# A change to a kernel

A Trainium2 kernel in raw Bass. Each change is traced through the code before it is run; then its result is given, and at the end why.

## The inputs

From the reference program:

~~~python
kernel_name = 'mk_macaron_d2_jaxref_r4_4a4f8f'
~~~

The reference program's inputs, by name, type and shape:

~~~text
L0_attn_x: float32 [8, 512, 256]
L0_attn_Wq: float32 [256, 256]
L0_attn_bq: float32 [256]
L0_attn_Wk: float32 [256, 256]
L0_attn_bk: float32 [256]
L0_attn_Wv: float32 [256, 256]
L0_attn_bv: float32 [256]
L0_attn_Wo: float32 [256, 256]
L0_attn_bo: float32 [256]
L0_attn_gamma: float32 [256]
L0_attn_beta: float32 [256]
L0_ffn_w_freq_real: float32 [256, 256]
L0_ffn_w_freq_imag: float32 [256, 256]
L0_ffn_bias: float32 [256]
L1_attn_w_in: float32 [256, 1024]
L1_attn_conv_w: float32 [512, 1, 4]
L1_attn_conv_b: float32 [512]
L1_attn_w_xproj: float32 [512, 32]
L1_attn_w_dt: float32 [512, 512]
L1_attn_b_dt: float32 [512]
L1_attn_A_log: float32 [512, 16]
L1_attn_D: float32 [512]
L1_attn_w_out: float32 [512, 256]
L1_attn_ln_g: float32 [256]
L1_attn_ln_b: float32 [256]
L1_ffn_gate_w: float32 [8, 256]
L1_ffn_gate_b: float32 [8]
L1_ffn_w0: float32 [8, 512, 256]
L1_ffn_b0: float32 [8, 512]
L1_ffn_w1: float32 [8, 512, 256]
L1_ffn_b1: float32 [8, 512]
L1_ffn_w2: float32 [8, 256, 512]
L1_ffn_b2: float32 [8, 256]
~~~

## The kernel

This version passes the check below. Parts that the changes do not touch are left out, as marked.

~~~python
from contextlib import ExitStack
import numpy as np
import concourse.bass as bass
# ... lines 4 to 9 stand in the diff
P = 128
NB, S, D = 8, 512, 256
TT = S // P
DC = D // P
H, DH = 16, 16
HG = 4
NG = H // HG
DI, NS, KC = 512, 16, 4
IC = DI // P
# ... lines 19 to 27 stand in the diff
    nc.all_engine_barrier(sems_to_clear=range(numbers[0], numbers[-1] + 1))
def linker(engine, sem):
    count = [0]
    def link(instruction):
        count[0] += 1
        instruction.then_inc(sem, 1)
        engine.wait_ge(sem, count[0])
# ... lines 35 to 60 stand in the diff
            last = nc.tensor.transpose(banks[c][:, q * P:(q + 1) * P], src[:, q, c * P:(c + 1) * P], ident[:, :])
        last.then_inc(done, 1)
def pe_project_tokens(nc, banks, lhs_t, weights, chunks, done):
    for q in range(TT):
# ... lines 65 to 67 left out
        if q % 2:
            last.then_inc(done, 1)
def mixer_matrix(nc, cos_d, sin_d, ncos_d, wr_d, wi_d, mix_d):
    with ExitStack() as ctx:
        sb = lambda n, s, t: ctx.enter_context(nc.sbuf_tensor(n, s, t))
        pb = lambda n: ctx.enter_context(nc.psum_tensor(n, [P, DC, D], F32))
# ... lines 74 to 77 left out
        with nc.Block() as block:
            @block.sync
            def _(sp):
                for dst, src in ((cos, cos_d), (sin, sin_d), (ncos, ncos_d), (wr, wr_d), (wi, wi_d)):
                    sp.dma_start(dst[:, :, :], src.rearrange("(c p) n -> p c n", p=P)).then_inc(t["mix_loaded"], 16)
                sp.wait_ge(t["mix_copied"], 1)
                sp.dma_start(mix_d.rearrange("(c p) n -> p c n", p=P), mix[:, :, :]).then_inc(t["mix_stored"], 16)
                sp.wait_ge(t["mix_stored"], 16)
            @block.tensor
            def _(pe):
# ... lines 88 to 103 left out
            def _(dve):
                for i, (dst, src) in enumerate(((pt, pt_ps), (nqt, nqt_ps))):
                    dve.wait_ge(t["parts_done"], i + 1)
                    nc.vector.tensor_copy(dst[:, :, :], src[:, :, :]).then_inc(t["parts_copied"], 1)
                dve.wait_ge(t["mix_done"], 1)
                nc.vector.tensor_scalar(mix[:, :, :], mix_ps[:, :, :], 0.5 / D, None, ALU.mult).then_inc(t["mix_copied"], 1)
        end_turn(nc, t)
def attention_stage(nc, x_d, x_out_d, w, tag="att"):
    with ExitStack() as ctx:
        sb = lambda n, s, t: ctx.enter_context(nc.sbuf_tensor(f"{tag}_{n}", s, t))
        pb = lambda n, s: ctx.enter_context(nc.psum_tensor(f"{tag}_{n}", s, F32))
        ident = sb("ident", [P, P], F32)
        pos = sb("pos", [P, TT, D], F32)
        mix, wq, wk, wv, wo = [sb(n, [P, DC, D], F32) for n in ("mix", "wq", "wk", "wv", "wo")]
        rows = {n: sb(n, [P, D], F32) for n in ("half_bias", "bv", "bo", "gamma", "beta")}
        bqc, bkc = sb("bqc", [P, DC], F32), sb("bkc", [P, DC], F32)
        ln = ln_buffers(sb)
        x0, xn, x0b, x1, h, hb, x1b, x2, x2b, o_tok = [
            sb(n, [P, TT, D], F32) for n in ("x0", "xn", "x0b", "x1", "h", "hb", "x1b", "x2", "x2b", "o_tok")]
        x_t = sb("x_t", [P, DC, S], F32)
# ... lines 124 to 139 left out
        setup = semaphores(nc, ctx, ["a_loaded", "pool_filled", "dve_filled"])
        loads = [(ident[:, :], w["ident"]), (pos[:, :, :], token_major(w["pos"]))]
# ... lines 142 to 146 left out
        with nc.Block() as block:
            @block.sync
            def _(sp):
                for dst, src in loads:
                    sp.dma_start(dst, src).then_inc(setup["a_loaded"], 16)
                sp.wait_ge(setup["a_loaded"], 16 * len(loads))
            @block.gpsimd
            def _(pool):
# ... lines 155 to 157 left out
                nc.gpsimd.memset(v_aug[:, :, :, 16:17], 1.0).then_inc(setup["pool_filled"], 1)
                pool.wait_ge(setup["pool_filled"], 3)
            @block.vector
            def _(dve):
                nc.vector.memset(k_st[96:98, :, :], 1.0).then_inc(setup["dve_filled"], 1)
                dve.wait_ge(setup["a_loaded"], 16 * len(loads))
                nc.vector.tensor_scalar(rows["half_bias"][:, :], rows["half_bias"][:, :], 0.5, None,
                                        ALU.mult).then_inc(setup["dve_filled"], 1)
        end_turn(nc, setup)
        t = semaphores(nc, ctx, ["x_loaded", "x_stored", "dve_step", "act_step", "pool_step", "var_ready", "rstd_ready",
# ... lines 168 to 174 stand in the diff
        q_piece, k_piece = (0, 0, 1, 1, 0, 2), (0, 1, 0, 1, 2, 0)
        with nc.Fori(0, NB) as b:
            with nc.Block() as block:
                @block.sync
                def _(sp):
                    sp.dma_start(x0[:, :, :], token_major(x_d[bass.ds(b * S, S), :])).then_inc(t["x_loaded"], 16)
                    ready = (t["hi_ready"], t["mid_ready"], t["lo_ready"])
                    for part in range(3):
                        sp.wait_ge(ready[part], 2)
# ... lines 184 to 196 left out
                def _(pool):
# ... lines 198 to 208 left out
                def _(act):
# ... lines 210 to 215 left out
                    for i in range(2 * DC):
                        act.wait_ge(t["qk_done"], i + 1)
                        bias = (bqc if i < DC else bkc)[:, i % DC:i % DC + 1]
# ... lines 219 to 252 left out
                    nc.vector.tensor_tensor(h[:, :, :], h[:, :, :], pos[:, :, :], ALU.add).then_inc(t["norm_ready"], 1)
# ... lines 254 to 404 left out
def mamba_stage(nc, x_d, x_out_d, w, tag="mamba"):
    with ExitStack() as ctx:
        sb = lambda n, s, t: ctx.enter_context(nc.sbuf_tensor(f"{tag}_{n}", s, t))
        pb = lambda n, s: ctx.enter_context(nc.psum_tensor(f"{tag}_{n}", s, F32))
        ident = sb("ident", [P, P], F32)
# ... lines 410 to 415 left out
        ln = ln_buffers(sb)
        x0, xm, xs, out = [sb(n, [P, TT, D], F32) for n in ("m_x0", "m_xm", "m_xs", "m_out")]
        x_t = sb("m_xt", [P, DC, S], F32)
# ... lines 419 to 426 left out
        setup = semaphores(nc, ctx, ["m_loaded", "pool_filled", "dve_filled", "act_filled"])
        loads = [(ident[:, :], w["ident"]), (pick[:, :, :], w["pick"]),
# ... lines 429 to 435 left out
        with nc.Block() as block:
            @block.sync
            def _(sp):
                for dst, src in loads:
                    sp.dma_start(dst, src).then_inc(setup["m_loaded"], 16)
                sp.wait_ge(setup["m_loaded"], 16 * len(loads))
            @block.gpsimd
            def _(pool):
                nc.gpsimd.memset(ln["neghalf"][:, :], -0.5).then_inc(setup["pool_filled"], 1)
                nc.gpsimd.memset(xpad[:, :, 0:KC - 1], 0.0).then_inc(setup["pool_filled"], 1)
                nc.gpsimd.memset(decay[:, :, :, 0:1], 0.0).then_inc(setup["pool_filled"], 1)
            @block.scalar
            def _(act):
                act.wait_ge(setup["m_loaded"], 16 * len(loads))
                nc.scalar.activation(a_neg[:, :, :], a_neg[:, :, :], ACT.Exp).then_inc(setup["act_filled"], 1)
            @block.vector
            def _(dve):
                dve.wait_ge(setup["act_filled"], 1)
                nc.vector.tensor_scalar(a_neg[:, :, :], a_neg[:, :, :], -1.0, None, ALU.mult).then_inc(setup["dve_filled"], 1)
        end_turn(nc, setup)
# ... lines 456 to 462 stand in the diff
            return one.rearrange("p (a s) -> p a s", a=1).broadcast_to([P, IC, S])
        def flat(x):
            return x.rearrange("p c s -> p (c s)")
        with nc.Fori(0, NB) as b:
            with nc.Block() as block:
                @block.sync
                def _(sp):
                    sp.dma_start(x0[:, :, :], token_major(x_d[bass.ds(b * S, S), :])).then_inc(t["x_loaded"], 16)
                    sp.wait_ge(t["out_ready"], 1)
                    sp.dma_start(token_major(x_out_d[bass.ds(b * S, S), :]), out[:, :, :]).then_inc(t["x_stored"], 16)
                    sp.wait_ge(t["x_stored"], 16)
                @block.gpsimd
                def _(pool):
# ... lines 476 to 487 left out
                def _(act):
# ... lines 489 to 528 left out
                    nc.vector.tensor_tensor(out[:, :, :], out[:, :, :], row(ln_b), ALU.add).then_inc(t["norm_ready"], 1)
# ... lines 530 to 571 left out
                    nc.vector.tensor_tensor(flat(yv[:, :, :]), flat(yv[:, :, :]), flat(zs[:, :, :]), ALU.mult).then_inc(t["y_ready"], 1)
# ... lines 573 to 579 left out
                def _(pe):
# ... lines 581 to 607 left out
                    for n in range(NS):
                        pe.wait_ge(t["read_ready"], n + 1)
                        if n + 2 < NS:
                            spread(n + 2)
                        for i in range(IC):
                            last = nc.tensor.matmul(banks["ya"][i], ident[:, :], read[:, n % 2, i, :], start=(n == 0), stop=(n == NS - 1))
                        last.then_inc(t["sum_done"], 1)
# ... lines 615 to 791 stand in the diff
    ang = 2 * np.pi * idx / D
    pos = np.arange(S, dtype=np.float32)[:, None]
    div = np.exp(np.arange(0, D, 2, dtype=np.float32) * np.float32(-np.log(10000.0) / D))
    pe = np.zeros((S, D), np.float32)
# ... lines 796 to 800 left out
    for part in range(3):
        pick[32 * part + np.arange(2 * NS), np.arange(2 * NS)] = 1.0
    pick = pick.astype(mybir.dt.np(BF16))
    out = {
# ... lines 805 to 812 left out
        "w_in": f("L1_attn_w_in"), "w_dt": f("L1_attn_w_dt"), "w_out": f("L1_attn_w_out"),
        "w_xproj3": np.concatenate([f("L1_attn_w_xproj")] * 3, axis=1),
        "ln_g": f("L1_attn_ln_g"), "ln_b": f("L1_attn_ln_b"),
        "conv_w": f("L1_attn_conv_w").reshape(IC, P, KC).transpose(1, 0, 2),
# ... lines 817 to 837 stand in the diff
    arrays = {"in_" + k: v for k, v in lay_out(**inputs).items()}
    arrays["in_x"] = np.ascontiguousarray(np.asarray(inputs["L0_attn_x"]).reshape(NB * S, D))
    nc = bacc.Bacc("TRN2", target_bir_lowering=False, num_devices=1)
    w = {k[3:]: nc.dram_tensor(k, a.shape, mybir.dt.from_np(a.dtype), kind="ExternalInput").ap() for k, a in arrays.items()}
    out_d = nc.dram_tensor("out_rows", (NB * S, D), F32, kind="ExternalOutput").ap()
# ... lines 843 to 845 left out
~~~

## The check

Each version is built for the chip and then run in the instruction-level simulator with its race detector on. The run must end, and the outputs must be finite and agree with the reference within bounds. A version can fail by a data race, a semaphore race, a deadlock, NaN or inf, wrong values, a read of memory that it has not written, or a refusal by the build. The simulator fills memory that was never written with NaN and refuses most reads of bytes that still belong to an earlier tile. The race detector takes semaphore waits and drains, with what follows from them, as order. Queue order serves between TensorE's matmuls and transposes, except in the row-tile case below; on another engine it does not order a compute instruction's write after an earlier compute instruction's read, whatever the distance. It also counts as data races, when nothing orders them, two engines on one PSUM bank and 32-partition quadrant, reads included; two matmuls from different row tiles of one tiling mode into one bank and quadrant; and two Pool instructions in which different Q7 cores both read or both write the same 16 partitions, the cores being counted from each operand's start partition. A wait on an engine's compute instruction covers its earlier compute instructions. Most reads of SBUF or PSUM bytes last written under another tensor's name are refused, padding included.

## Change 1, to the kernel above

~~~diff
--- before.py
+++ after.py
@@ -4,6 +4,7 @@
 from concourse import mybir
 F32 = mybir.dt.float32
 BF16 = mybir.dt.bfloat16
+I32 = mybir.dt.int32
 ALU = mybir.AluOpType
 ACT = mybir.ActivationFunctionType
 AX = mybir.AxisListType
@@ -19,9 +20,15 @@
 E, HID = 8, 512
 HC = HID // P
 EPS = 1e-5
+NT = NB * TT
+NTILE = 72
+TILES = 12
+FIRST_SEMAPHORE = 100
+SOFTWARE = 5
 NPIECE = 6
-def semaphores(nc, ctx, names):
-    return {n: ctx.enter_context(nc.semaphore(n)) for n in names}
+def semaphores(nc, ctx, names, after=None, software=0):
+    first = max(s.num for s in after.values()) + 1 if after else FIRST_SEMAPHORE + SOFTWARE - software
+    return {n: ctx.enter_context(nc.semaphore(n, num=first + i)) for i, n in enumerate(names)}
 def end_turn(nc, sems):
     numbers = sorted(s.num for s in sems.values())
     assert numbers == list(range(numbers[0], numbers[-1] + 1))
@@ -35,26 +42,26 @@
     return link
 def token_major(dram_rows):
     return dram_rows.rearrange("(q p) d -> p q d", p=P)
-def dve_layernorm(nc, dve, link, src, dst, ln, var_ready, rstd_ready, turn):
-    for q in range(TT):
+def dve_layernorm(nc, dve, link, src, dst, ln, var_ready, rstd_ready, turn, tiles=TT):
+    for q in range(tiles):
         last = nc.vector.bn_stats(ln["stats"][:, q, :], src[:, q, :])
     link(last)
-    for q in range(TT):
+    for q in range(tiles):
         last = nc.vector.bn_aggr(ln["mv"][:, q, :], ln["stats"][:, q, :])
     link(last)
     nc.vector.tensor_scalar(ln["vareps"][:, :], ln["mv"][:, :, 1], EPS, None, ALU.add).then_inc(var_ready, 1)
     dve.wait_ge(rstd_ready, turn)
-    for q in range(TT):
+    for q in range(tiles):
         last = nc.vector.tensor_scalar(dst[:, q, :], src[:, q, :], ln["mv"][:, q, 0:1],
                                        ln["rstd"][:, q:q + 1], ALU.subtract, ALU.mult)
     return last
 def pool_rstd(nc, pool, ln, var_ready, rstd_ready, turn):
     pool.wait_ge(var_ready, turn)
     nc.gpsimd.tensor_tensor(ln["rstd"][:, :], ln["vareps"][:, :], ln["neghalf"][:, :], ALU.pow).then_inc(rstd_ready, 1)
-def ln_buffers(sb):
-    return {"stats": sb("ln_stats", [P, TT, 6], F32), "mv": sb("ln_mv", [P, TT, 2], F32),
-            "vareps": sb("ln_vareps", [P, TT], F32), "rstd": sb("ln_rstd", [P, TT], F32),
-            "neghalf": sb("ln_neghalf", [P, TT], F32)}
+def ln_buffers(sb, tiles=TT):
+    return {"stats": sb("ln_stats", [P, tiles, 6], F32), "mv": sb("ln_mv", [P, tiles, 2], F32),
+            "vareps": sb("ln_vareps", [P, tiles], F32), "rstd": sb("ln_rstd", [P, tiles], F32),
+            "neghalf": sb("ln_neghalf", [P, tiles], F32)}
 def pe_transpose_tokens(nc, banks, src, ident, done):
     for c in range(DC):
         for q in range(TT):
@@ -168,7 +175,7 @@
                            "biased", "norm_ready", "tr_done", "xt_ready", "tok_done", "tok_used",
                            "qk_done", "q_in", "k_in", "hi_ready", "mid_ready", "lo_ready", "stacked",
                            "v_done", "v_ready", "sc_done", "sc_used", "negmax_ready", "nmt_done", "nm_ready", *(f"nm_placed{g}" for g in range(NG)),
-                           "st_done", "probs_ready", "pv_done", "ot_ready", "otr_done", "o_ready"])
+                           "st_done", "probs_ready", "pv_done", "ot_ready", "otr_done", "o_ready"], after=setup)
         nm_placed = [t["nm_placed0"], t["nm_placed1"], t["nm_placed2"], t["nm_placed3"]]
         def bc(row):
             return row[:, :].rearrange("p (a d) -> p a d", a=1).broadcast_to([P, TT, D])
@@ -456,7 +463,7 @@
         t = semaphores(nc, ctx, ["x_loaded", "x_stored", "dve_step", "act_step", "var_ready", "rstd_ready", "norm_ready", "sum_ready",
                            "tr_done", "xt_ready", "in_done", "in_used", "conv_ready", "xb_ready", "xd_done", "bc_ready",
                            "dt_done", "u_ready", "abs_ready", "ln_ready", "dtx_ready", "b_done", "c_done", "b_ready",
-                           "decay_ready", "drive_ready", "scan_done", "read_ready", "sum_done", "y_ready", "tok_done", "out_ready"])
+                           "decay_ready", "drive_ready", "scan_done", "read_ready", "sum_done", "y_ready", "tok_done", "out_ready"], after=setup)
         def row(r):
             return r[:, :].rearrange("p (a d) -> p a d", a=1).broadcast_to([P, TT, D])
         def over_blocks(one):
@@ -615,177 +622,361 @@
                     pe.wait_ge(t["y_ready"], 1)
                     pe_project_tokens(nc, banks["b"], yv, w_out, IC, t["tok_done"])
             end_turn(nc, t)
-def dense_moe_stage(nc, x_d, x_out_d, w, tag="moe"):
+def moe_stage(nc, x_d, x_out_d, w, slots_d, expert_out_d, tag="moe"):
     with ExitStack() as ctx:
         sb = lambda n, s, t: ctx.enter_context(nc.sbuf_tensor(f"{tag}_{n}", s, t))
-        pb = lambda n, s: ctx.enter_context(nc.psum_tensor(f"{tag}_{n}", s, F32))
         ident = sb("ident", [P, P], F32)
-        w0, w1 = sb("w0", [P, DC, E, HID], F32), sb("w1", [P, DC, E, HID], F32)
-        w2 = sb("w2", [P, HC, E, D], F32)
-        b0, b1 = sb("b0", [P, E, HC], F32), sb("b1", [P, E, HC], F32)
-        b2 = sb("b2", [E, D], F32)
-        gate_w, gate_b = sb("gate_w", [P, DC, E], F32), sb("gate_b", [P, E], F32)
-        lower = sb("lower", [P, E, E], F32)
-        ln = ln_buffers(sb)
-        x0, xn, acc = [sb(n, [P, TT, D], F32) for n in ("d_x0", "d_xn", "d_acc")]
-        x_t = sb("d_xt", [P, DC, S], F32)
-        logit, expl, gates = [sb(n, [P, TT, E], F32) for n in ("logit", "expl", "gates")]
-        ahead, tie = sb("ahead", [P, TT, E, E], F32), sb("tie", [P, TT, E, E], F32)
-        rank, top, den = sb("rank", [P, TT, E], F32), sb("top", [P, TT], F32), sb("den", [P, TT], F32)
-        gates_t = sb("gates_t", [E, S], F32)
-        sil, hid = sb("sil", [P, 2, S], F32), sb("hid", [P, 2, HC, S], F32)
-        hp = pb("hp", [P, 4, S])
-        op = pb("op", [P, 2, S])
-        tp = pb("tp", [P, 2, S])
-        op_banks, tp_banks = [op[:, i, :] for i in range(2)], [tp[:, i, :] for i in range(2)]
-        setup = semaphores(nc, ctx, ["d_loaded", "pool_filled"])
-        loads = [(ident[:, :], w["ident"]), (w0[:, :, :, :], w["w0"]), (w1[:, :, :, :], w["w1"]), (w2[:, :, :, :], w["w2"]),
-                 (b0[:, :, :], w["b0"]), (b1[:, :, :], w["b1"]), (b2[:, :], w["b2"]), (gate_w[:, :, :], w["gate_w"]),
-                 (gate_b[:, :], w["gate_b"].partition_broadcast(P)), (lower[:, :, :], w["lower"].partition_broadcast(P))]
+        w0, w1, w2 = sb("w0", [P, DC, E * HID], F32), sb("w1", [P, DC, E * HID], F32), sb("w2", [P, HC, E * D], F32)
+        b0, b1, b2 = sb("b0", [P, E * HID], F32), sb("b1", [P, E * HID], F32), sb("b2", [P, E * D], F32)
+        slot = sb("slot", [P, 2, NT], I32)
+        weight = sb("weight", [P, 2, NT], F32)
+        expert_of = sb("expert_of", [P, NTILE], I32)
+        big = semaphores(nc, ctx, ["sent", *(f"row_loaded{i}" for i in range(SOFTWARE - 1)), "weights_loaded", "zeroed"],
+                         software=SOFTWARE)
+        with ExitStack() as part:
+            moe_route(nc, part, x_d, w, slots_d, tag, ident, (w0, w1, w2, b0, b1, b2), slot, weight, expert_of, big)
+        with ExitStack() as part:
+            moe_experts(nc, part, slots_d, expert_out_d, tag, ident, (w0, w1, w2, b0, b1, b2), expert_of, big)
+        with ExitStack() as part:
+            moe_combine(nc, part, x_d, x_out_d, expert_out_d, tag, slot, weight, big)
+        end_turn(nc, big)
+def moe_route(nc, ctx, x_d, w, slots_d, tag, ident, weights, slot, weight, expert_of, big):
+    sb = lambda n, s, t: ctx.enter_context(nc.sbuf_tensor(f"{tag}_{n}", s, t))
+    pb = lambda n, s: ctx.enter_context(nc.psum_tensor(f"{tag}_{n}", s, F32))
+    HALF = NT // 2
+    gate_w, gate_b = sb("gate_w", [P, DC, E], F32), sb("gate_b", [P, E], F32)
+    lower = sb("lower", [P, E, E], F32)
+    before = sb("before", [P, P], F32)
+    ones = sb("ones", [P, P], F32)
+    keep = sb("keep", [P, E, NT], F32)
+    step = sb("step", [P, NT], F32)
+    number = sb("number", [P, NTILE], F32)
+    zeros = sb("zeros", [P, D], F32)
+    ln = ln_buffers(sb, HALF)
+    xn = sb("xn", [P, NT, D], F32)
+    x_t = sb("x_t", [P, 2, DC, S], F32)
+    logit, expl, gates, rank = [sb(n, [P, NT, E], F32) for n in ("logit", "expl", "gates", "rank")]
+    ahead, tie = sb("ahead", [P, NT, E, E], BF16), sb("tie", [P, NT, E, E], BF16)
+    is_first, is_second, chosen = [sb(n, [P, NT, E], F32) for n in ("is_first", "is_second", "chosen")]
+    top, den = sb("top", [P, NT], F32), sb("den", [P, NT], F32)
+    per_tile, running, base = [sb(n, [P, E, NT], F32) for n in ("per_tile", "running", "base")]
+    n_tiles, tiles_to, first_tile = [sb(n, [P, E], F32) for n in ("n_tiles", "tiles_to", "first_tile")]
+    place, picked = sb("place", [P, NT, E], F32), sb("picked", [P, NT, E], F32)
+    slot_f = sb("slot_f", [P, 2, NT], F32)
+    ended, expert_f = sb("ended", [P, NTILE, E], F32), sb("expert_f", [P, NTILE], F32)
+    tp, lp = pb("tp", [P, 4, S]), pb("lp", [P, 2, S])
+    cum, tot = pb("cum", [P, S]), pb("tot", [P, S])
+    t = semaphores(nc, ctx, ["x_loaded0", "x_loaded1", "r_loaded", "pool_filled", "dve_step", "var_ready", "rstd_ready", "norm_ready",
+                             "tr_done", "xt_ready", "logit_done", "logit_ready", "shift_ready", "exp_ready", "chosen_ready",
+                             "count_done", "slots_ready"], after=big)
+    x_loaded = [t["x_loaded0"], t["x_loaded1"]]
+    small = [(gate_w[:, :, :], w["gate_w"]), (gate_b[:, :], w["gate_b"].partition_broadcast(P)),
+             (lower[:, :, :], w["lower"].partition_broadcast(P)), (before[:, :], w["before"]), (ident[:, :], w["ident"]),
+             (keep[:, :, :], w["keep"].partition_broadcast(P)), (step[:, :], w["step"].partition_broadcast(P)),
+             (number[:, :], w["number"].partition_broadcast(P))]
+    w0, w1, w2, b0, b1, b2 = weights
+    large = [(w0[:, :, :], w["w0"]), (w1[:, :, :], w["w1"]), (w2[:, :, :], w["w2"]),
+             (b0[:, :], w["b0"].partition_broadcast(P)), (b1[:, :], w["b1"].partition_broadcast(P)),
+             (b2[:, :], w["b2"].partition_broadcast(P))]
+    def tiles_first(x):
+        return x.rearrange("p e q -> p q e")
+    def per_token(x):
+        return x.rearrange("p (q a) -> p q a", a=1).broadcast_to([P, NT, E])
+    with nc.Block() as block:
+        @block.sync
+        def _(sp):
+            for half in range(2):
+                rows = x_d[half * HALF * P:(half + 1) * HALF * P, :]
+                sp.dma_start(xn[:, half * HALF:(half + 1) * HALF, :], token_major(rows)).then_inc(x_loaded[half], 16)
+                if half == 0:
+                    for dst, src in small:
+                        sp.dma_start(dst, src).then_inc(t["r_loaded"], 16)
+            sp.wait_ge(t["pool_filled"], 3)
+            for j in range(NTILE):
+                sp.dma_start(slots_d[j * P:(j + 1) * P, :], zeros[:, :]).then_inc(big["zeroed"], 16)
+            for dst, src in large:
+                sp.dma_start(dst, src).then_inc(big["weights_loaded"], 16)
+            sp.wait_ge(big["weights_loaded"], 16 * len(large))
+        @block.gpsimd
+        def _(pool):
+            nc.gpsimd.memset(ln["neghalf"][:, :], -0.5).then_inc(t["pool_filled"], 1)
+            nc.gpsimd.memset(ones[:, :], 1.0).then_inc(t["pool_filled"], 1)
+            nc.gpsimd.memset(zeros[:, :], 0.0).then_inc(t["pool_filled"], 1)
+            pool.wait_ge(t["pool_filled"], 3)
+            for half in range(2):
+                pool_rstd(nc, pool, ln, t["var_ready"], t["rstd_ready"], half + 1)
+            pool.wait_ge(t["slots_ready"], 1)
+            pool.wait_ge(big["zeroed"], 16 * NTILE)
+            for q in range(NT):
+                for k in range(2):
+                    nc.gpsimd.indirect_dma_start(slots_d[:, :], bass.IndirectOffsetOnAxis(slot[:, k, q:q + 1], 0),
+                                                 xn[:, q, :], None, bounds_check=NTILE * P - 1, oob_is_err=True).then_inc(big["sent"], 16)
+            pool.wait_ge(big["sent"], 16 * 2 * NT)
+        @block.scalar
+        def _(act):
+            for g in range(NT // TT):
+                for c in range(DC):
+                    act.wait_ge(t["tr_done"], DC * g + c + 1)
+                    if g >= 2:
+                        act.wait_ge(t["logit_done"], g - 1)
+                    nc.scalar.copy(x_t[:, g % 2, c, :], tp[:, DC * (g % 2) + c, :]).then_inc(t["xt_ready"], 1)
+            act.wait_ge(t["shift_ready"], 1)
+            nc.scalar.activation(expl[:, :, :], logit[:, :, :], ACT.Exp).then_inc(t["exp_ready"], 1)
+        @block.vector
+        def _(dve):
+            link = linker(dve, t["dve_step"])
+            for half in range(2):
+                part = xn[:, half * HALF:(half + 1) * HALF, :]
+                dve.wait_ge(x_loaded[half], 16)
+                dve_layernorm(nc, dve, link, part, part, ln, t["var_ready"], t["rstd_ready"], half + 1, HALF).then_inc(t["norm_ready"], 1)
+                dve.wait_ge(t["norm_ready"], half + 1)
+            dve.wait_ge(t["r_loaded"], 16 * len(small))
+            for half in range(2):
+                dve.wait_ge(t["logit_done"], (half + 1) * NT // TT // 2)
+                last = nc.vector.tensor_tensor(logit[:, half * HALF:(half + 1) * HALF, :],
+                                               lp[:, half, 0:HALF * E].rearrange("p (q e) -> p q e", e=E),
+                                               gate_b[:, :].rearrange("p (a e) -> p a e", a=1).broadcast_to([P, HALF, E]), ALU.add)
+            link(last)
+            mine = logit[:, :, :].rearrange("p q (e a) -> p q e a", a=1).broadcast_to([P, NT, E, E])
+            others = logit[:, :, :].rearrange("p q (a e) -> p q a e", a=1).broadcast_to([P, NT, E, E])
+            lowers = lower[:, :, :].rearrange("p (a e) j -> p a e j", a=1).broadcast_to([P, NT, E, E])
+            nc.vector.tensor_tensor(ahead[:, :, :, :], others, mine, ALU.is_gt)
+            nc.vector.tensor_tensor(tie[:, :, :, :], others, mine, ALU.is_equal)
+            link(nc.vector.tensor_reduce(top[:, :], logit[:, :, :], axis=AX.X, op=ALU.max))
+            nc.vector.tensor_tensor(logit[:, :, :], logit[:, :, :], per_token(top[:, :]), ALU.subtract).then_inc(t["shift_ready"], 1)
+            link(nc.vector.tensor_tensor(tie[:, :, :, :], tie[:, :, :, :], lowers, ALU.mult))
+            link(nc.vector.tensor_tensor(ahead[:, :, :, :], ahead[:, :, :, :], tie[:, :, :, :], ALU.add))
+            link(nc.vector.tensor_reduce(rank[:, :, :], ahead[:, :, :, :], axis=AX.X, op=ALU.add))
+            nc.vector.tensor_scalar(is_first[:, :, :], rank[:, :, :], 0.0, None, ALU.is_equal)
+            nc.vector.tensor_scalar(is_second[:, :, :], rank[:, :, :], 1.0, None, ALU.is_equal)
+            nc.vector.tensor_scalar(chosen[:, :, :], rank[:, :, :], 2.0, None, ALU.is_lt).then_inc(t["chosen_ready"], 1)
+            dve.wait_ge(t["exp_ready"], 1)
+            dve.wait_ge(t["chosen_ready"], 1)
+            link(nc.vector.tensor_tensor(expl[:, :, :], expl[:, :, :], chosen[:, :, :], ALU.mult))
+            link(nc.vector.tensor_reduce(den[:, :], expl[:, :, :], axis=AX.X, op=ALU.add))
+            link(nc.vector.reciprocal(den[:, :], den[:, :]))
+            link(nc.vector.tensor_scalar(den[:, :], den[:, :], 0.5, None, ALU.mult))
+            link(nc.vector.tensor_tensor(gates[:, :, :], expl[:, :, :], per_token(den[:, :]), ALU.mult))
+            dve.wait_ge(t["count_done"], 2)
+            link(nc.vector.tensor_copy(per_tile[:, :, :], tot[:, 0:NT * E].rearrange("p (q e) -> p e q", e=E)))
+            link(nc.vector.tensor_tensor_scan(running[:, :, :].rearrange("p e q -> p (e q)"), keep[:, :, :].rearrange("p e q -> p (e q)"),
+                                              per_tile[:, :, :].rearrange("p e q -> p (e q)"), 0.0, ALU.mult, ALU.add))
+            count = running[:, :, NT - 1:NT].broadcast_to([P, E, NT])
+            steps = step[:, :].rearrange("p (a q) -> p a q", a=1).broadcast_to([P, E, NT])
+            link(nc.vector.tensor_tensor(base[:, :, :], count, steps, ALU.is_gt))
+            link(nc.vector.tensor_reduce(n_tiles[:, :], base[:, :, :], axis=AX.X, op=ALU.add))
+            link(nc.vector.tensor_tensor_scan(tiles_to[:, :], ones[:, 0:E], n_tiles[:, :], 0.0, ALU.mult, ALU.add))
+            link(nc.vector.tensor_tensor(first_tile[:, :], tiles_to[:, :], n_tiles[:, :], ALU.subtract))
+            link(nc.vector.tensor_tensor(per_tile[:, :, :], running[:, :, :], per_tile[:, :, :], ALU.subtract))
+            firsts = first_tile[:, :].rearrange("p (e a) -> p e a", a=1).broadcast_to([P, E, NT])
+            link(nc.vector.scalar_tensor_tensor(base[:, :, :], firsts, float(P), per_tile[:, :, :], ALU.mult, ALU.add))
+            link(nc.vector.tensor_tensor(place[:, :, :], cum[:, 0:NT * E].rearrange("p (q e) -> p q e", e=E), tiles_first(base[:, :, :]), ALU.add))
+            for k, mark in enumerate((is_first, is_second)):
+                link(nc.vector.tensor_tensor(picked[:, :, :], mark[:, :, :], place[:, :, :], ALU.mult))
+                link(nc.vector.tensor_reduce(slot_f[:, k, :], picked[:, :, :], axis=AX.X, op=ALU.add))
+                link(nc.vector.tensor_tensor(picked[:, :, :], mark[:, :, :], gates[:, :, :], ALU.mult))
+                link(nc.vector.tensor_reduce(weight[:, k, :], picked[:, :, :], axis=AX.X, op=ALU.add))
+            nc.vector.tensor_copy(slot[:, :, :], slot_f[:, :, :]).then_inc(t["slots_ready"], 1)
+            ends = tiles_to[:, :].rearrange("p (a e) -> p a e", a=1).broadcast_to([P, NTILE, E])
+            numbers = number[:, :].rearrange("p (j a) -> p j a", a=1).broadcast_to([P, NTILE, E])
+            link(nc.vector.tensor_tensor(ended[:, :, :], ends, numbers, ALU.is_le))
+            link(nc.vector.tensor_reduce(expert_f[:, :], ended[:, :, :], axis=AX.X, op=ALU.add))
+            link(nc.vector.tensor_scalar(expert_f[:, :], expert_f[:, :], float(E - 1), None, ALU.min))
+            link(nc.vector.tensor_copy(expert_of[:, :], expert_f[:, :]))
+        @block.tensor
+        def _(pe):
+            pe.wait_ge(t["r_loaded"], 16 * len(small))
+            pe.wait_ge(t["pool_filled"], 3)
+            def transpose_group(g):
+                pe.wait_ge(t["norm_ready"], g // (HALF // TT) + 1)
+                if g >= 2:
+                    pe.wait_ge(t["xt_ready"], DC * (g - 1))
+                pe_transpose_tokens(nc, [tp[:, DC * (g % 2) + c, :] for c in range(DC)], xn[:, g * TT:(g + 1) * TT, :], ident, t["tr_done"])
+            transpose_group(0)
+            for g in range(NT // TT):
+                if g + 1 < NT // TT:
+                    transpose_group(g + 1)
+                pe.wait_ge(t["xt_ready"], DC * (g + 1))
+                for q in range(TT):
+                    col = (g * TT + q) % HALF * E
+                    for c in range(DC):
+                        last = nc.tensor.matmul(lp[:, g * TT // HALF, col:col + E], x_t[:, g % 2, c, q * P:(q + 1) * P], gate_w[:, c, :],
+                                                start=(c == 0), stop=(c == DC - 1))
+                last.then_inc(t["logit_done"], 1)
+            pe.wait_ge(t["chosen_ready"], 1)
+            marks = chosen[:, :, :].rearrange("p q e -> p (q e)")
+            nc.tensor.matmul(cum[:, 0:NT * E], before[:, :], marks, start=True, stop=True).then_inc(t["count_done"], 1)
+            nc.tensor.matmul(tot[:, 0:NT * E], ones[:, :], marks, start=True, stop=True).then_inc(t["count_done"], 1)
+    end_turn(nc, t)
+def moe_experts(nc, ctx, slots_d, expert_out_d, tag, ident, weights, expert_of, big):
+    sb = lambda n, s, t: ctx.enter_context(nc.sbuf_tensor(f"{tag}_{n}", s, t))
+    pb = lambda n, s: ctx.enter_context(nc.psum_tensor(f"{tag}_{n}", s, F32))
+    w0, w1, w2, b0, b1, b2 = weights
+    NX = 4
+    xs, ys = sb("xs", [P, NX, D], F32), sb("ys", [P, 2, D], F32)
+    xs_t = sb("xs_t", [P, 2, DC, P], F32)
+    z, up, sil, hid = [sb(n, [P, 2, HID], F32) for n in ("z", "up", "sil", "hid")]
+    hid_t = sb("hid_t", [P, 2, HC, P], F32)
+    tp = pb("tpx", [P, S])
+    h0, h1 = pb("h0", [P, 2, S]), pb("h1", [P, 2, S])
+    hp = pb("hpx", [P, 2, S])
+    op = pb("opx", [P, S])
+    t = semaphores(nc, ctx, ["xs_loaded0", "xs_loaded1", "xs_loaded2", "xs_loaded3", "xs_tr_done", "xs_t_ready", "h1_done", "h0_done",
+                             "z_ready", "up_ready", "sil_ready", "hid_ready", "hid_tr_done", "hid_t_ready", "out_done", "ys_ready",
+                             "ys_stored0", "ys_stored1"], after=big)
+    xs_loaded = [t[f"xs_loaded{i}"] for i in range(NX)]
+    ys_stored = [t["ys_stored0"], t["ys_stored1"]]
+    with nc.Fori(0, NTILE // TILES) as r:
         with nc.Block() as block:
             @block.sync
             def _(sp):
-                for dst, src in loads:
-                    sp.dma_start(dst, src).then_inc(setup["d_loaded"], 16)
-                sp.wait_ge(setup["d_loaded"], 16 * len(loads))
+                def store(i):
+                    sp.wait_ge(t["ys_ready"], i + 1)
+                    sp.dma_start(expert_out_d[bass.ds((r * TILES + i) * P, P), :], ys[:, i % 2, :]).then_inc(ys_stored[i % 2], 16)
+                for i in range(TILES):
+                    if i >= NX:
+                        sp.wait_ge(t["xs_tr_done"], i - NX + 1)
+                    sp.dma_start(xs[:, i % NX, :], slots_d[bass.ds((r * TILES + i) * P, P), :]).then_inc(xs_loaded[i % NX], 16)
+                    if i >= NX:
+                        store(i - NX)
+                for i in range(TILES - NX, TILES):
+                    store(i)
+                for k in range(2):
+                    sp.wait_ge(ys_stored[k], 16 * (TILES // 2))
             @block.gpsimd
             def _(pool):
-                nc.gpsimd.memset(ln["neghalf"][:, :], -0.5).then_inc(setup["pool_filled"], 1)
-        end_turn(nc, setup)
-        t = semaphores(nc, ctx, ["x_loaded", "x_stored", "dve_step", "var_ready", "rstd_ready", "norm_ready", "tr_done", "xt_ready",
-                           "logit_done", "shift_ready", "exp_ready", "gate_ready", "gt_done", "gt_ready", "b2_done", "acc_ready",
-                           "h_done", "sil_ready", "hid_ready", "out_done", "comb_done", "out_ready"])
-        with nc.Fori(0, NB) as b:
-            with nc.Block() as block:
-                @block.sync
-                def _(sp):
-                    sp.dma_start(x0[:, :, :], token_major(x_d[bass.ds(b * S, S), :])).then_inc(t["x_loaded"], 16)
-                    sp.wait_ge(t["comb_done"], E)
-                    sp.dma_start(token_major(x_out_d[bass.ds(b * S, S), :]), acc[:, :, :]).then_inc(t["x_stored"], 16)
-                    sp.wait_ge(t["x_stored"], 16)
-                @block.gpsimd
-                def _(pool):
-                    pool_rstd(nc, pool, ln, t["var_ready"], t["rstd_ready"], 1)
-                @block.scalar
-                def _(act):
+                for i in range(TILES):
+                    pool.wait_ge(t["sil_ready"], i + 1)
+                    pool.wait_ge(t["up_ready"], i + 1)
+                    if i >= 2:
+                        pool.wait_ge(t["hid_tr_done"], i - 1)
+                    nc.gpsimd.tensor_tensor(hid[:, i % 2, :], up[:, i % 2, :], sil[:, i % 2, :], ALU.mult).then_inc(t["hid_ready"], 1)
+            @block.scalar
+            def _(act):
+                def copy_rows(i):
+                    act.wait_ge(t["xs_tr_done"], i + 1)
+                    if i >= 2:
+                        act.wait_ge(t["h0_done"], i - 1)
+                    nc.scalar.copy(xs_t[:, i % 2, :, :].rearrange("p c s -> p (c s)"), tp[:, 0:DC * P]).then_inc(t["xs_t_ready"], 1)
+                def copy_hidden(i):
+                    act.wait_ge(t["hid_tr_done"], i + 1)
+                    if i >= 2:
+                        act.wait_ge(t["out_done"], i - 1)
+                    nc.scalar.copy(hid_t[:, i % 2, :, :].rearrange("p c s -> p (c s)"), hp[:, i % 2, :]).then_inc(t["hid_t_ready"], 1)
+                copy_rows(0)
+                for i in range(TILES):
+                    if i + 1 < TILES:
+                        copy_rows(i + 1)
+                    act.wait_ge(t["z_ready"], i + 1)
+                    if i >= 2:
+                        act.wait_ge(t["hid_ready"], i - 1)
+                    nc.scalar.activation(sil[:, i % 2, :], z[:, i % 2, :], ACT.Silu).then_inc(t["sil_ready"], 1)
+                    if i:
+                        copy_hidden(i - 1)
+                copy_hidden(TILES - 1)
+            @block.vector
+            def _(dve):
+                def finish(i, e):
+                    dve.wait_ge(t["out_done"], i + 1)
+                    if i >= 2:
+                        dve.wait_ge(ys_stored[i % 2], 16 * (i // 2))
+                    nc.vector.tensor_tensor(ys[:, i % 2, :], op[:, 0:D], b2[:, bass.ds(e * D, D)], ALU.add).then_inc(t["ys_ready"], 1)
+                was = None
+                for i in range(TILES):
+                    e = dve.value_load(expert_of[0:1, bass.ds(r * TILES + i, 1)], min_val=0, max_val=E - 1)
+                    dve.wait_ge(t["h1_done"], i + 1)
+                    if i >= 2:
+                        dve.wait_ge(t["sil_ready"], i - 1)
+                    nc.vector.tensor_tensor(z[:, i % 2, :], h1[:, i % 2, :], b1[:, bass.ds(e * HID, HID)], ALU.add).then_inc(t["z_ready"], 1)
+                    dve.wait_ge(t["h0_done"], i + 1)
+                    if i >= 2:
+                        dve.wait_ge(t["hid_ready"], i - 1)
+                    nc.vector.tensor_tensor(up[:, i % 2, :], h0[:, i % 2, :], b0[:, bass.ds(e * HID, HID)], ALU.add).then_inc(t["up_ready"], 1)
+                    if i:
+                        finish(i - 1, was)
+                    was = e
+                finish(TILES - 1, was)
+            @block.tensor
+            def _(pe):
+                def transpose_rows(i):
+                    pe.wait_ge(xs_loaded[i % NX], 16 * (i // NX + 1))
+                    if i:
+                        pe.wait_ge(t["xs_t_ready"], i)
                     for c in range(DC):
-                        act.wait_ge(t["tr_done"], c + 1)
-                        nc.scalar.copy(x_t[:, c, :], tp_banks[c]).then_inc(t["xt_ready"], 1)
-                    act.wait_ge(t["shift_ready"], 1)
-                    nc.scalar.activation(expl[:, :, :], logit[:, :, :], ACT.Exp).then_inc(t["exp_ready"], 1)
-                    act.wait_ge(t["gt_done"], 1)
-                    nc.scalar.copy(gates_t[:, :], tp[0:E, 1, :]).then_inc(t["gt_ready"], 1)
-                    for n in range(E * HC):
-                        act.wait_ge(t["h_done"], n + 1)
-                        if n >= 2:
-                            act.wait_ge(t["hid_ready"], n - 1)
-                        nc.scalar.activation(sil[:, n % 2, :], hp[:, 2 * (n % 2) + 1, :], ACT.Silu,
-                                             bias=b1[:, n // HC, n % HC:n % HC + 1]).then_inc(t["sil_ready"], 1)
-                @block.vector
-                def _(dve):
-                    link = linker(dve, t["dve_step"])
-                    dve.wait_ge(t["x_loaded"], 16)
-                    dve_layernorm(nc, dve, link, x0, xn, ln, t["var_ready"], t["rstd_ready"], 1).then_inc(t["norm_ready"], 1)
-                    dve.wait_ge(t["logit_done"], 1)
-                    link(nc.vector.tensor_tensor(logit[:, :, :], tp[:, 0, 0:TT * E].rearrange("p (q e) -> p q e", q=TT),
-                                                 gate_b[:, :].rearrange("p (a e) -> p a e", a=1).broadcast_to([P, TT, E]), ALU.add))
-                    for q in range(TT):
-                        mine = logit[:, q, :].rearrange("p (e a) -> p e a", a=1).broadcast_to([P, E, E])
-                        others = logit[:, q, :].rearrange("p (a e) -> p a e", a=1).broadcast_to([P, E, E])
-                        nc.vector.tensor_tensor(ahead[:, q, :, :], others, mine, ALU.is_gt)
-                        last = nc.vector.tensor_tensor(tie[:, q, :, :], others, mine, ALU.is_equal)
-                    link(nc.vector.tensor_reduce(top[:, :], logit[:, :, :], axis=AX.X, op=ALU.max))
-                    for q in range(TT):
-                        last = nc.vector.tensor_tensor(tie[:, q, :, :], tie[:, q, :, :], lower[:, :, :], ALU.mult)
-                    link(last)
-                    nc.vector.tensor_tensor(logit[:, :, :], logit[:, :, :],
-                                            top[:, :].rearrange("p (q a) -> p q a", a=1).broadcast_to([P, TT, E]),
-                                            ALU.subtract).then_inc(t["shift_ready"], 1)
-                    for q in range(TT):
-                        last = nc.vector.tensor_tensor(ahead[:, q, :, :], ahead[:, q, :, :], tie[:, q, :, :], ALU.add)
-                    link(last)
-                    link(nc.vector.tensor_reduce(rank[:, :, :], ahead[:, :, :, :], axis=AX.X, op=ALU.add))
-                    link(nc.vector.tensor_scalar(rank[:, :, :], rank[:, :, :], 2.0, None, ALU.is_lt))
-                    dve.wait_ge(t["exp_ready"], 1)
-                    link(nc.vector.tensor_tensor(expl[:, :, :], expl[:, :, :], rank[:, :, :], ALU.mult))
-                    link(nc.vector.tensor_reduce(den[:, :], expl[:, :, :], axis=AX.X, op=ALU.add))
-                    link(nc.vector.reciprocal(den[:, :], den[:, :]))
-                    link(nc.vector.tensor_scalar(den[:, :], den[:, :], 0.5, None, ALU.mult))
-                    nc.vector.tensor_tensor(gates[:, :, :], expl[:, :, :],
-                                            den[:, :].rearrange("p (q a) -> p q a", a=1).broadcast_to([P, TT, E]),
-                                            ALU.mult).then_inc(t["gate_ready"], 1)
-                    for i in range(2):
-                        dve.wait_ge(t["b2_done"], i + 1)
-                        nc.vector.tensor_tensor(acc[:, 2 * i:2 * i + 2, :], op_banks[i].rearrange("p (a d) -> p a d", a=2),
-                                                x0[:, 2 * i:2 * i + 2, :], ALU.add).then_inc(t["acc_ready"], 1)
-                    def combine(e):
-                        for q in range(TT):
-                            dve.wait_ge(t["out_done"], 2 * e + q // 2 + 1)
-                            if q == 0:
-                                dve.wait_ge(t["acc_ready"], 2)
-                                if e:
-                                    dve.wait_ge(t["comb_done"], e)
-                            last = nc.vector.scalar_tensor_tensor(acc[:, q, :], op[:, q // 2, (q % 2) * D:(q % 2 + 1) * D],
-                                                                  gates[:, q, e:e + 1], acc[:, q, :], ALU.mult, ALU.add)
-                        last.then_inc(t["comb_done"], 1)
-                    for n in range(E * HC):
-                        e, hc = n // HC, n % HC
-                        if hc == 0 and e >= 2:
-                            dve.wait_ge(t["out_done"], 2 * (e - 1))
-                        dve.wait_ge(t["sil_ready"], n + 1)
-                        nc.vector.scalar_tensor_tensor(hid[:, e % 2, hc, :], hp[:, 2 * (n % 2), :], b0[:, e, hc:hc + 1], sil[:, n % 2, :],
-                                                       ALU.add, ALU.mult).then_inc(t["hid_ready"], 1)
-                        if hc == 2 and e:
-                            combine(e - 1)
-                    combine(E - 1)
-                @block.tensor
-                def _(pe):
-                    pe.wait_ge(t["norm_ready"], 1)
-                    pe_transpose_tokens(nc, tp_banks, xn, ident, t["tr_done"])
-                    pe.wait_ge(t["xt_ready"], DC)
-                    for q in range(TT):
+                        last = nc.tensor.transpose(tp[:, c * P:(c + 1) * P], xs[:, i % NX, c * P:(c + 1) * P], ident[:, :])
+                    last.then_inc(t["xs_tr_done"], 1)
+                def up_products(i, e):
+                    pe.wait_ge(t["xs_t_ready"], i + 1)
+                    if i >= 2:
+                        pe.wait_ge(t["up_ready"], i - 1)
+                    for out, wgt, done in ((h1, w1, t["h1_done"]), (h0, w0, t["h0_done"])):
                         for c in range(DC):
-                            last = nc.tensor.matmul(tp[:, 0, q * E:(q + 1) * E], x_t[:, c, q * P:(q + 1) * P], gate_w[:, c, :],
+                            last = nc.tensor.matmul(out[:, i % 2, :], xs_t[:, i % 2, c, :], wgt[:, c, bass.ds(e * HID, HID)],
                                                     start=(c == 0), stop=(c == DC - 1))
-                    last.then_inc(t["logit_done"], 1)
-                    def hidden(n):
-                        e, hc = n // HC, n % HC
-                        if n >= 2:
-                            pe.wait_ge(t["hid_ready"], n - 1)
-                        for j, wgt in enumerate((w0, w1)):
-                            for c in range(DC):
-                                last = nc.tensor.matmul(hp[:, 2 * (n % 2) + j, :], wgt[:, c, e, hc * P:(hc + 1) * P], x_t[:, c, :],
-                                                        start=(c == 0), stop=(c == DC - 1))
-                        last.then_inc(t["h_done"], 1)
-                    def down(e):
-                        pe.wait_ge(t["hid_ready"], HC * (e + 1))
-                        if e:
-                            pe.wait_ge(t["comb_done"], e)
-                        for q in range(TT):
-                            for hc in range(HC):
-                                last = nc.tensor.matmul(op[:, q // 2, (q % 2) * D:(q % 2 + 1) * D], hid[:, e % 2, hc, q * P:(q + 1) * P],
-                                                        w2[:, hc, e, :], start=(hc == 0), stop=(hc == HC - 1))
-                            if q % 2:
-                                last.then_inc(t["out_done"], 1)
-                    hidden(0)
-                    hidden(1)
-                    pe.wait_ge(t["gate_ready"], 1)
-                    for q in range(TT):
-                        last = nc.tensor.transpose(tp[0:E, 1, q * P:(q + 1) * P], gates[:, q, :], ident[:, :])
-                    last.then_inc(t["gt_done"], 1)
-                    pe.wait_ge(t["gt_ready"], 1)
-                    for q in range(TT):
-                        last = nc.tensor.matmul(op[:, q // 2, (q % 2) * D:(q % 2 + 1) * D], gates_t[:, q * P:(q + 1) * P], b2[:, :],
-                                                start=True, stop=True)
-                        if q % 2:
-                            last.then_inc(t["b2_done"], 1)
-                    pe.wait_ge(t["acc_ready"], 2)
-                    for n in range(2, E * HC):
-                        hidden(n)
-                        if n % HC == 0:
-                            down(n // HC - 1)
-                    down(E - 1)
-            end_turn(nc, t)
+                        last.then_inc(done, 1)
+                def transpose_hidden(i):
+                    pe.wait_ge(t["hid_ready"], i + 1)
+                    if i >= 2:
+                        pe.wait_ge(t["hid_t_ready"], i - 1)
+                    for c in range(HC):
+                        last = nc.tensor.transpose(hp[:, i % 2, c * P:(c + 1) * P], hid[:, i % 2, c * P:(c + 1) * P], ident[:, :])
+                    last.then_inc(t["hid_tr_done"], 1)
+                def down_products(i, e):
+                    pe.wait_ge(t["hid_t_ready"], i + 1)
+                    if i:
+                        pe.wait_ge(t["ys_ready"], i)
+                    for c in range(HC):
+                        last = nc.tensor.matmul(op[:, 0:D], hid_t[:, i % 2, c, :], w2[:, c, bass.ds(e * D, D)], start=(c == 0), stop=(c == HC - 1))
+                    last.then_inc(t["out_done"], 1)
+                transpose_rows(0)
+                was = None
+                for i in range(TILES):
+                    e = pe.value_load(expert_of[0:1, bass.ds(r * TILES + i, 1)], min_val=0, max_val=E - 1)
+                    if i + 1 < TILES:
+                        transpose_rows(i + 1)
+                    up_products(i, e)
+                    if i:
+                        transpose_hidden(i - 1)
+                        down_products(i - 1, was)
+                    was = e
+                transpose_hidden(TILES - 1)
+                down_products(TILES - 1, was)
+        end_turn(nc, t)
+def moe_combine(nc, ctx, x_d, x_out_d, expert_out_d, tag, slot, weight, big):
+    sb = lambda n, s, t: ctx.enter_context(nc.sbuf_tensor(f"{tag}_{n}", s, t))
+    NR = SOFTWARE - 1
+    rows = sb("rows", [P, NR, 2, D], F32)
+    x = sb("xc", [P, NT, D], F32)
+    t = semaphores(nc, ctx, ["xc_loaded", "first_added", "added", "x_stored"], after=big)
+    row_loaded = [big[f"row_loaded{i}"] for i in range(NR)]
+    with nc.Block() as block:
+        @block.sync
+        def _(sp):
+            sp.dma_start(x[:, :, :], token_major(x_d)).then_inc(t["xc_loaded"], 16)
+            for g in range(NT // TT):
+                sp.wait_ge(t["added"], TT * (g + 1))
+                sp.dma_start(token_major(x_out_d[g * S:(g + 1) * S, :]), x[:, g * TT:(g + 1) * TT, :]).then_inc(t["x_stored"], 16)
+            sp.wait_ge(t["x_stored"], 16 * (NT // TT))
+        @block.gpsimd
+        def _(pool):
+            for q in range(NT):
+                if q >= NR:
+                    pool.wait_ge(t["added"], q - NR + 1)
+                for k in range(2):
+                    nc.gpsimd.indirect_dma_start(rows[:, q % NR, k, :], None, expert_out_d[:, :],
+                                                 bass.IndirectOffsetOnAxis(slot[:, k, q:q + 1], 0),
+                                                 bounds_check=NTILE * P - 1, oob_is_err=True).then_inc(row_loaded[q % NR], 16)
+        @block.vector
+        def _(dve):
+            dve.wait_ge(t["xc_loaded"], 16)
+            for q in range(NT):
+                dve.wait_ge(row_loaded[q % NR], 32 * (q // NR + 1))
+                nc.vector.scalar_tensor_tensor(x[:, q, :], rows[:, q % NR, 0, :], weight[:, 0, q:q + 1], x[:, q, :],
+                                               ALU.mult, ALU.add).then_inc(t["first_added"], 1)
+                dve.wait_ge(t["first_added"], q + 1)
+                nc.vector.scalar_tensor_tensor(x[:, q, :], rows[:, q % NR, 1, :], weight[:, 1, q:q + 1], x[:, q, :],
+                                               ALU.mult, ALU.add).then_inc(t["added"], 1)
+    end_turn(nc, t)
 def lay_out(**a):
     f = lambda n: np.asarray(a[n])
     idx = np.outer(np.arange(D), np.arange(D)) % D
@@ -817,21 +1008,27 @@
         "A_log": f("L1_attn_A_log").reshape(IC, P, NS).transpose(1, 0, 2),
         "conv_b": f("L1_attn_conv_b").reshape(IC, P).T, "b_dt": f("L1_attn_b_dt").reshape(IC, P).T,
         "skip": f("L1_attn_D").reshape(IC, P).T,
-        "w0": f("L1_ffn_w0").reshape(E, HID, DC, P).transpose(3, 2, 0, 1), "w1": f("L1_ffn_w1").reshape(E, HID, DC, P).transpose(3, 2, 0, 1),
-        "w2": f("L1_ffn_w2").reshape(E, D, HC, P).transpose(3, 2, 0, 1),
-        "b0": f("L1_ffn_b0").reshape(E, HC, P).transpose(2, 0, 1), "b1": f("L1_ffn_b1").reshape(E, HC, P).transpose(2, 0, 1),
-        "b2": f("L1_ffn_b2"), "gate_w": f("L1_ffn_gate_w").reshape(E, DC, P).transpose(2, 1, 0), "gate_b": f("L1_ffn_gate_b"),
+        "w0": f("L1_ffn_w0").reshape(E, HID, DC, P).transpose(3, 2, 0, 1).reshape(P, DC, E * HID),
+        "w1": f("L1_ffn_w1").reshape(E, HID, DC, P).transpose(3, 2, 0, 1).reshape(P, DC, E * HID),
+        "w2": f("L1_ffn_w2").reshape(E, D, HC, P).transpose(3, 2, 0, 1).reshape(P, HC, E * D),
+        "b0": f("L1_ffn_b0").reshape(E * HID), "b1": f("L1_ffn_b1").reshape(E * HID), "b2": f("L1_ffn_b2").reshape(E * D),
+        "gate_w": f("L1_ffn_gate_w").reshape(E, DC, P).transpose(2, 1, 0), "gate_b": f("L1_ffn_gate_b"),
         "lower": np.tril(np.ones((E, E), np.float32), -1),
+        "before": np.triu(np.ones((P, P), np.float32), 1),
+        "keep": np.tile(np.arange(NT) > 0, (E, 1)).astype(np.float32),
+        "step": (P * np.arange(NT)).astype(np.float32), "number": np.arange(NTILE, dtype=np.float32),
     }
     return {k: np.ascontiguousarray(v) for k, v in out.items()}
 def build(nc, w, out_d):
     rows = lambda name: nc.dram_tensor(name, (NB * S, D), F32).ap()
     mix, x3, x4, x5 = nc.dram_tensor("mix_matrix", (D, D), F32).ap(), rows("x3_rows"), rows("x4_rows"), rows("x5_rows")
+    slots = nc.dram_tensor("slot_rows", (NTILE * P, D), F32).ap()
+    expert_out = nc.dram_tensor("expert_rows", (NTILE * P, D), F32).ap()
     mixer_matrix(nc, w["cos"], w["sin"], w["ncos"], w["w_real"], w["w_imag"], mix)
     attention_stage(nc, w["x"], x3, {**w, "mix": mix})
-    dense_moe_stage(nc, x3, x4, w, "moe1")
+    moe_stage(nc, x3, x4, w, slots, expert_out, "moe1")
     mamba_stage(nc, x4, x5, w)
-    dense_moe_stage(nc, x5, out_d, w, "moe2")
+    moe_stage(nc, x5, out_d, w, slots, expert_out, "moe2")
 def kernel(**inputs):
     import concourse.bacc as bacc
     from concourse.bass_utils import run_bass_kernel_spmd
~~~

### Trace

1. Hunks in order.
- Adds `I32`.
- Adds NT = 32, NTILE = 72, TILES = 12, FIRST_SEMAPHORE = 100, SOFTWARE = 5; `semaphores` now assigns explicit numbers.
- `dve_layernorm` and `ln_buffers` take `tiles`.
- Attention `t` gets `after=setup`.
- Mamba `t` gets `after=setup`.
- `dense_moe_stage` becomes `moe_stage`, `moe_route`, `moe_experts`, `moe_combine`: new SBUF, PSUM, DRAM `slots_d`, `expert_out_d`, semaphore sets `big` and `t`, indirect DMAs, `value_load`.
- `lay_out` flattens weights and biases and adds `before`, `keep`, `step`, `number`.
- `build` adds `slot_rows`, `expert_rows` and calls `moe_stage` twice.

2. Semaphore numbers. `big`: first = 100 + 5 − 5 = 100; `sent` 100, `row_loaded0..3` 101–104, `weights_loaded` 105, `zeroed` 106. Route, experts and combine `t` start at 107. Attention `setup` is 105–107, its `t` starts at 108 and stays far below 256. Pool-issued DMAs use only 100–104. Each set is contiguous, as `end_turn` asserts. Every caller without `after` starts at 105, after the previous stage's contexts have closed. Lines for the mixer's set are left out.

3. SBUF space per partition in `moe_stage`, held across all three parts.
- `ident` 512 B.
- `w0`, `w1`: 2 × 4096 × 4 = 32768 B each; `w2`: 4 × 2048 × 4 = 32768 B. Sum 98304.
- `b0`, `b1`: 16384 each; `b2`: 8192. Sum 40960.
- `slot` 256, `weight` 256, `expert_of` 288.
Total 140576 B.

4. SBUF added by `moe_route`.
- `gate_w` 64, `gate_b` 32, `lower` 256, `before` 512, `ones` 512, `keep` 1024, `step` 128, `number` 288, `zeros` 1024: 3840.
- `ln` with 16 tiles: 384 + 128 + 3 × 64 = 704.
- `xn` 32768; `x_t` 2 × 2 × 512 × 4 = 8192.
- `logit`, `expl`, `gates`, `rank`: 4096.
- `ahead`, `tie` in BF16: 4096 each, 8192.
- three marks 3072; `top`, `den` 256; `per_tile`, `running`, `base` 3072; three [P, E] 96; `place`, `picked` 2048; `slot_f` 256; `ended` 2304; `expert_f` 288.
Sum 69184. Total 209760 B. The Trainium skill, page "SBUF — State Buffer", leaves about 208 KiB after the descriptor scratch. The margin is about 3,100 B over some 45 tensors, so the sum fits unless alignment padding is large. Experts adds 28 KiB and combine 40 KiB, both smaller. PSUM: route 4 + 2 + 1 + 1 = 8 banks, experts 1 + 2 + 2 + 2 + 1 = 8 banks; both fit exactly.

5. BF16 operands. `ahead` holds `is_gt` plus `tie × lowers`, values 0 or 1, exact. The reduce into `rank` writes F32, so no accumulation lands in BF16.

6. Route, PSUM ordering. `transpose_group(g)` for g = 2 writes `tp` banks 0–1 after `xt_ready >= 2`, the copies of group 0. The copy into `x_t[:, g % 2]` waits `logit_done >= g - 1`. `lp[:, 0]` is read after `logit_done >= 4` (`(half + 1) * NT // TT // 2` = 4), while PE writes bank 1 for g = 4..7. Groups in one bank run one after another on disjoint columns, so `start=True` harms no open sum. This closes.

7. Route, in-place layernorm. Half 1's `bn_stats` overwrites `stats` after the links; `mv` and `rstd` are last read by instructions covered by `dve.wait_ge(t["norm_ready"], half + 1)`. Pool rewrites `rstd` after `var_ready >= 2`, which follows that wait. Ordered.

8. Route, VectorE neighbours. `logit` is overwritten after the link on `top`, which covers the two compares. `is_first` and `is_second` are covered by `dve.wait_ge(t["chosen_ready"], 1)`. The copy into `slot` carries `slots_ready`; the four links that follow cover it. `ones[:, 0:E]` is read after `count_done`, which PE raises after `pool_filled >= 3`.

9. Slot arithmetic. 8192 rows over 8 experts need at most 64 + 7 tiles, under 72. `running` restarts at q = 0 through `keep`; `before[k, m] = 1` for k < m gives the exclusive count in a tile. Slots are unique. `step` covers counts up to 4096. `expert_of[j]` counts `tiles_to <= j`, capped at 7. Unused rows are zeros written under `zeroed`; scatters wait `zeroed >= 1152`.

10. Can two scatters race on `slots_d`? All 64 name `slots_d[:, :]` and are in flight together with no wait between them. The rows actually written are disjoint by step 9. Whether the detector takes the whole pattern or the indexed rows, the Trainium skill does not say; the hardware accesses do not overlap.

11. Descriptor space on the Pool queue. The 64 scatters of 128 rows are issued back to back. The Trainium skill, page "Debugging Trainium Hangs", warns of overflow of the 16 KiB carveout. One engine side needs about 9 descriptors of 16 B per DMA, 64 × 9 × 16 = 9216 B, below that size.

12. Shared DMA semaphores. `sent`, `zeroed`, `weights_loaded`, `r_loaded`, `x_stored` are waited only at their full counts. `row_loaded[q % 4]`: for q = 4 the gathers wait `added >= 1`, which follows the wait at 32 for q = 0, so 64 can be met only by q = 4's pair. `xs_loaded[0]` for i = 4 follows `xs_tr_done >= 1`, itself after the wait at 16. `ys_stored[0]`: `finish(2)` waits 16; store 2 needs `ys_ready >= 3`, raised after that wait. The final count is 96 each, with six stores each. No wait is ambiguous.

13. Experts, buffer reuse. `tp`: transpose i waits `xs_t_ready >= i`. `h1`, `h0` slot: `up_ready >= i - 1` covers the earlier `z` read on VectorE. `z`: `sil_ready >= i - 1`. `up`, `sil`: `hid_ready >= i - 1`. `hid`: `hid_tr_done >= i - 1`. `hp`: `hid_t_ready >= i - 1`. `hid_t`: `out_done >= i - 1`. `op`: `ys_ready >= i`. PE writes `h0[:, i % 2]` while VectorE reads `h1`, another bank.

14. Deadlock? SP at i = 4 waits `xs_tr_done >= 1`, loads 4, then `store(0)` waits `ys_ready >= 1`. That needs `finish(0)` after `up` of tile 1, needing loads 0–2 only. ACT runs `copy_rows(2)`, silu 1, then `copy_hidden(0)`; PE has issued `transpose_rows(2)`, `up_products(1)`, `transpose_hidden(0)` before it waits. `finish(2)` needs store 0, already issued. The last trip drains through stores 8–11. No cycle.

15. Register slices. `bass.ds(e * HID, HID)` sits on the moving operand of the matmuls and on an SBUF input of VectorE, bounded 0..7. Twelve values per trip are loaded; the builder's register budget is not printed.

16. Combine. `x[:, q]` second write follows `first_added >= q + 1`; stores wait `added >= 4(g + 1)`; every row of `expert_out_d` was written over 6 × 12 tiles before the barrier. `weight` carries the 0.5, and `b2` is added inside `ys`, matching the dense form. The second stage re-zeroes `slots_d` after barriers.

17. Weighing. No certain fault appears in the printed lines. What remains possible is a build refusal (thin SBUF margin, registers, four-dimensional broadcasts) and the detector's view of the scatters. The riskiest new access is the scatter into `slots_d`, closed by `pool.wait_ge(big["zeroed"], 16 * NTILE)`, `slots_ready` and the unique slots. The forecast is a pass.

Verdict before the run: it passes the check (chance of passing: 57 in 100).

### Result

The version failed with a semaphore race.

~~~text
SemaphoreRace: Pool (I-5484) drains, which waits for semaphore $100 sent to reach 2048, the software DGE's count for the DMAs it queued on it, but the semaphore is at 1024 after being decremented or cleared without a dma_reset: on hardware Pool is still waiting (dma_reset the semaphore before clearing it).
~~~

## Trying a fix

Pool's drain expects 2048 on semaphore $100, `sent`, but finds 1024. One `moe_route` queues NT * 2 = 64 scatters, worth 64 * 16 = 1024; two stages give 2048. Between them the added line `end_turn(nc, big)` clears numbers 100 to 106, while the software DGE's running count stays. The second route's own wait for 1024 passes, but the drain still lacks 1024. The four `row_loaded` semaphores have the same slip: 8 * 32 = 256 each per stage, then cleared. A repair has to keep the semaphores equal to the queued counts. No printed line shows a form of dma_reset, so the five stay allocated across both stages, are never cleared, and their waits count on from the first stage. `weights_loaded` and `zeroed`, fed by SP, may still be cleared.

~~~diff
--- before.py
+++ after.py
@@ -623,5 +623,5 @@
                     pe_project_tokens(nc, banks["b"], yv, w_out, IC, t["tok_done"])
             end_turn(nc, t)
-def moe_stage(nc, x_d, x_out_d, w, slots_d, expert_out_d, tag="moe"):
+def moe_stage(nc, x_d, x_out_d, w, slots_d, expert_out_d, software, turn, tag="moe"):
     with ExitStack() as ctx:
         sb = lambda n, s, t: ctx.enter_context(nc.sbuf_tensor(f"{tag}_{n}", s, t))
@@ -632,14 +632,14 @@
         weight = sb("weight", [P, 2, NT], F32)
         expert_of = sb("expert_of", [P, NTILE], I32)
-        big = semaphores(nc, ctx, ["sent", *(f"row_loaded{i}" for i in range(SOFTWARE - 1)), "weights_loaded", "zeroed"],
-                         software=SOFTWARE)
+        clearable = semaphores(nc, ctx, ["weights_loaded", "zeroed"])
+        big = {**software, **clearable}
         with ExitStack() as part:
-            moe_route(nc, part, x_d, w, slots_d, tag, ident, (w0, w1, w2, b0, b1, b2), slot, weight, expert_of, big)
+            moe_route(nc, part, x_d, w, slots_d, tag, ident, (w0, w1, w2, b0, b1, b2), slot, weight, expert_of, big, turn)
         with ExitStack() as part:
             moe_experts(nc, part, slots_d, expert_out_d, tag, ident, (w0, w1, w2, b0, b1, b2), expert_of, big)
         with ExitStack() as part:
-            moe_combine(nc, part, x_d, x_out_d, expert_out_d, tag, slot, weight, big)
-        end_turn(nc, big)
-def moe_route(nc, ctx, x_d, w, slots_d, tag, ident, weights, slot, weight, expert_of, big):
+            moe_combine(nc, part, x_d, x_out_d, expert_out_d, tag, slot, weight, big, turn)
+        end_turn(nc, clearable)
+def moe_route(nc, ctx, x_d, w, slots_d, tag, ident, weights, slot, weight, expert_of, big, turn):
     sb = lambda n, s, t: ctx.enter_context(nc.sbuf_tensor(f"{tag}_{n}", s, t))
     pb = lambda n, s: ctx.enter_context(nc.psum_tensor(f"{tag}_{n}", s, F32))
@@ -712,5 +712,5 @@
                     nc.gpsimd.indirect_dma_start(slots_d[:, :], bass.IndirectOffsetOnAxis(slot[:, k, q:q + 1], 0),
                                                  xn[:, q, :], None, bounds_check=NTILE * P - 1, oob_is_err=True).then_inc(big["sent"], 16)
-            pool.wait_ge(big["sent"], 16 * 2 * NT)
+            pool.wait_ge(big["sent"], 16 * 2 * NT * turn)
         @block.scalar
         def _(act):
@@ -943,5 +943,5 @@
                 down_products(TILES - 1, was)
         end_turn(nc, t)
-def moe_combine(nc, ctx, x_d, x_out_d, expert_out_d, tag, slot, weight, big):
+def moe_combine(nc, ctx, x_d, x_out_d, expert_out_d, tag, slot, weight, big, turn):
     sb = lambda n, s, t: ctx.enter_context(nc.sbuf_tensor(f"{tag}_{n}", s, t))
     NR = SOFTWARE - 1
@@ -971,5 +971,5 @@
             dve.wait_ge(t["xc_loaded"], 16)
             for q in range(NT):
-                dve.wait_ge(row_loaded[q % NR], 32 * (q // NR + 1))
+                dve.wait_ge(row_loaded[q % NR], 32 * ((turn - 1) * (NT // NR) + q // NR + 1))
                 nc.vector.scalar_tensor_tensor(x[:, q, :], rows[:, q % NR, 0, :], weight[:, 0, q:q + 1], x[:, q, :],
                                                ALU.mult, ALU.add).then_inc(t["first_added"], 1)
@@ -1027,7 +1027,9 @@
     mixer_matrix(nc, w["cos"], w["sin"], w["ncos"], w["w_real"], w["w_imag"], mix)
     attention_stage(nc, w["x"], x3, {**w, "mix": mix})
-    moe_stage(nc, x3, x4, w, slots, expert_out, "moe1")
-    mamba_stage(nc, x4, x5, w)
-    moe_stage(nc, x5, out_d, w, slots, expert_out, "moe2")
+    with ExitStack() as ctx:
+        software = semaphores(nc, ctx, ["sent", *(f"row_loaded{i}" for i in range(SOFTWARE - 1))], software=SOFTWARE)
+        moe_stage(nc, x3, x4, w, slots, expert_out, software, 1, "moe1")
+        mamba_stage(nc, x4, x5, w)
+        moe_stage(nc, x5, out_d, w, slots, expert_out, software, 2, "moe2")
 def kernel(**inputs):
     import concourse.bacc as bacc
~~~

`sent` now climbs to 1024 and then 2048, and each `row_loaded` to 256 and then 512, so every drain finds the queued count. The clearable pair takes 105 and 106, so the later sets still begin at 107 and the ranges stay contiguous. New risks are a wrong offset in the second stage, semaphores left nonzero at the end, and a fault in the second combine that the early stop hid. The same buffer waits served the first stage, so a pass is likely. Chance of passing: 79 in 100.

The patched version passed the check.

The run confirms that the five Pool-fed semaphores, left uncleared and counted on through `turn`, end the race; it was not run on a chip. The patch cures the fault within one run and adds no wait. It gives up the reset between stages: each caller must pass the right `turn`, and the five stay nonzero after `build`. The `sent` and `row_loaded` parts were not tested apart; no further printed line shows the slip.

## Why change 1 failed

The deciding rule comes from the message: a semaphore that counts DMAs queued on the software DGE needs a `dma_reset` before it is cleared if later DMAs issued from Pool reuse it, because Pool's drain then waits for the running count. The Trainium skill, page "DMA: Bandwidth & Descriptors", asks for a dedicated semaphore that is 0 at first DMA use.

`end_turn` is unchanged from the earlier passing kernel, whose printed lines issue no DMA from Pool, so its clears met no such count there. The message says that Pool would still be waiting on hardware; this was not run on a chip.

The trace in hindsight. Step 2 held the facts, "Pool-issued DMAs use only 100–104", and checked that the numbers are contiguous and in range, but not what a clear does before the second call reuses them. Its sentence "Every caller without `after` starts at 105" also passes over `big`, which has no `after` and which the same step puts at 100. Step 12 closed with "No wait is ambiguous" after testing the explicit waits of one call. Step 16 looked at the second `moe_stage` call only for `slots_d`. Step 17 then wrote that "No certain fault appears in the printed lines", though `end_turn(nc, big)` and both `moe_stage` calls are printed, and its list of remaining risks leaves the clear out.

The trace assumed that a clear resets a Pool DMA semaphore as fully as any other. `SOFTWARE` set 100–104 apart, yet they lay inside the cleared range.

Step 11 applied the figure of 9 descriptors, given for a 1 MiB transfer to 128 partitions, to indirect scatters without support. The space sums of steps 3 and 4 recount correctly (140576 B, 69184 B). The patched version leaves alone the risks named in step 17 (space, registers, four-dimensional broadcasts, unordered scatters), and it passed the check.

To carry over. When a change adds DMAs issued from Pool, follow each completion semaphore's number through every `sems_to_clear` range and every later call that reuses it. By the message, a clear without `dma_reset` leaves the software DGE's count ahead of the semaphore, and when later DMAs issued from Pool reuse it, Pool's drain waits for that count.
